# A change to a kernel

A Trainium2 kernel in Tile for eight cores. Each change is traced through the code before it is run; then its result is given, and at the end why.

## The inputs

From the reference program:

~~~python
kernel_name = 'mk_rec_standalone_d1_rec_r8_242de6'
_drawn_inputs = setup_float32
def setup_float32(seed: int=0):
    np.random.seed(seed)
    _w = jnp.asarray
    def _rec_inputs():
        import jax
        import jax.numpy as jnp
        _rk = jax.random.key(0)
        r_x = -0.000718957 + 1.00057 * jax.random.normal(jax.random.fold_in(_rk, 1), (512, 40, 32), jnp.float32)
        return r_x
    r_x = _rec_inputs()
    def _L0_rec_setup():
        import jax, jax.numpy as jnp
        import numpy as np
        B, F0, D = (256, 40, 32)
        LAYER0, LAYER1 = (128, 128)
        key = jax.random.key(0)
        k1, k2, k3 = jax.random.split(key, 3)
        x = jax.random.normal(k1, (B, F0, D), dtype=jnp.float32)
        W0 = jax.random.normal(k2, (F0, F0, LAYER0), dtype=jnp.float32) * 0.05
        b0 = jnp.zeros((LAYER0,), dtype=jnp.float32)
        W1 = jax.random.normal(k3, (F0, LAYER0 // 2, LAYER1), dtype=jnp.float32) * 0.05
        b1 = jnp.zeros((LAYER1,), dtype=jnp.float32)
        return {'x': x, 'W0': W0, 'b0': b0, 'W1': W1, 'b1': b1}
    _L0_rec_all = _L0_rec_setup()
    _L0_rec_in = {k: v for k, v in _L0_rec_all.items() if k in ('W0', 'b0', 'W1', 'b1')}
    del _L0_rec_all
    return {'r_x': r_x, 'L0_rec_W0': _L0_rec_in['W0'], 'L0_rec_b0': _L0_rec_in['b0'], 'L0_rec_W1': _L0_rec_in['W1'], 'L0_rec_b1': _L0_rec_in['b1']}
def setup_float32(seed=0):
    import zlib
    import numpy as np
    out = dict(_drawn_inputs(seed))
    spreads = {'L0_rec_b0': (0.0, 0.312), 'L0_rec_b1': (0.0, 0.1)}
    factors = {}
    for name, (base, spread) in spreads.items():
        noise = np.random.default_rng([zlib.crc32(name.encode()), seed]).standard_normal(out[name].shape)
        drawn = base * np.exp(spread * noise) if base else spread * noise
        out[name] = jnp.asarray(drawn.astype(out[name].dtype))
    for name, factor in factors.items():
        out[name] = (out[name] * factor).astype(out[name].dtype)
    return out
def setup_inputs():
    return {k: jnp.asarray(v).astype(jnp.bfloat16) for k, v in setup_float32(0).items()}
~~~

## The kernel

This version passes the check below.

~~~python
from contextlib import ExitStack
import numpy as np
import ml_dtypes
from concourse import bass, mybir
BF = mybir.dt.bfloat16
F32 = mybir.dt.float32
ACTF = mybir.ActivationFunctionType
ALU = mybir.AluOpType
AX = mybir.AxisListType
F, D, R = 40, 32, 128
NB = 64
CHUNKS = [8, 16, 16, 16, 8]
STARTS = [0, 8, 24, 40, 56]
NT = 7
KR = 120
GD = (1, 8, 15)
GN = (7, 7, 6)
def input_shard_spec():
    return {"r_x": (("core_a", "core_b", "hbm"), None, None)}
def _pairs():
    rows = {}
    for g in range(3):
        for t in range(GN[g]):
            for p in range(39):
                rows[t, 40 * g + p] = divmod(41 * p + GD[g] + t, 40)
    for i in range(F):
        rows[6, 80 + i] = (i, i)
    assert len({frozenset(r) for r in rows.values()}) == 820
    return rows
def _consts():
    sel = np.zeros((104, 4, 128), np.float32)
    cd = np.zeros((128, NT, 56), np.float32)
    for (t, p), (i, j) in _pairs().items():
        base = 64 * (t % 2)
        sel[base + i, t // 2, p] = 1.0
        sel[base + j, t // 2, p] = 1.0
        if i == j:
            cd[p, t, 16 + i] = 2.0
        else:
            cd[p, t, 16 + i] = -1.0
            cd[p, t, 16 + j] = -1.0
    for p in range(64, 80):
        cd[p, 6, p - 64] = 1.0
    selh = np.zeros((128, 4, 128), np.float32)
    for p in range(128):
        for J in range(4):
            selh[4 * (p % 16) + J, J, p] = 1.0
    ident = np.eye(128, dtype=np.float32)
    bf = ml_dtypes.bfloat16
    return (sel.astype(bf).reshape(104, -1),
            np.concatenate([cd.reshape(128, -1), selh.reshape(128, -1), ident], 1).astype(bf))
def _ap(t, offset, dims):
    return bass.AP(tensor=t.tensor, offset=t.offset + offset, ap=[list(d) for d in dims])
def kernel(tc, ins, outs):
    nc = tc.nc
    x, w0, b0, w1, b1 = (ins[k][:] for k in ("r_x", "L0_rec_W0", "L0_rec_b0", "L0_rec_W1", "L0_rec_b1"))
    w0_rows = w0.rearrange("i j s -> (i j) s")
    out = outs[0][:, :].rearrange("(r p) f -> p r f", r=8)
    c_sel, c_rest = _consts()
    d_sel = nc.inline_tensor(c_sel, name="c_sel")
    d_rest = nc.inline_tensor(c_rest, name="c_rest")
    NC = len(CHUNKS)
    ncol = [nb * D for nb in CHUNKS]
    colsl = [slice(s * D, (s + nb) * D) for s, nb in zip(STARTS, CHUNKS)]
    bsl = [slice(s, s + nb) for s, nb in zip(STARTS, CHUNKS)]
    rw = lambda r: r * R
    LO = 1386
    SCR = 2360 - LO
    with (
        tc.sbuf_pool(name="const", bufs=1) as cp,
        tc.sbuf_pool(name="work", bufs=2) as wp,
        tc.tile_pool(name="scr", bufs=1, space=bass.MemoryType.DRAM) as dp,
        tc.psum_pool(name="ps_a", bufs=2) as pa,
        tc.psum_pool(name="ps_b", bufs=1) as pb,
        tc.psum_pool(name="ps_c", bufs=2) as pc,
        ExitStack() as late,
    ):
        xd = [dp.tile([F, n], BF, name=f"xd{c}") for c, n in enumerate(ncol)]
        hd = [dp.tile([64, n], BF, name=f"hd{c}") for c, n in enumerate(ncol)]
        wd = dp.tile([SCR, R], BF, name="wd")
        sel = cp.tile([104, 4, 128], BF, name="sel")
        rest = cp.tile([128, NT * 56 + 512 + 128], BF, name="rest")
        cd = rest[:, 0:NT * 56].rearrange("p (t m) -> p t m", t=NT)
        selh = rest[:, NT * 56:NT * 56 + 512].rearrange("p (j m) -> p j m", j=4)
        ident = rest[:, NT * 56 + 512:]
        xt = [cp.tile([104, n], BF, name=f"xt{c}") for c, n in enumerate((256, 512, 1280))]
        wn = cp.tile([KR, NT, 128], BF, name="wn")
        wt = cp.tile([KR, NT, 128], BF, name="wt")
        v = cp.tile([KR, NT, 128], BF, name="v")
        w1s = [cp.tile([128, 4, 128], BF, name=f"w1s{i}") for i in range(5)]
        bias_b = cp.tile([128, 2], BF, name="bias_b")
        bias = cp.tile([128, 2], F32, name="bias")
        xa = [cp.tile([128, 5, n], BF, name=f"xa{c}") for c, n in enumerate(ncol)]
        ysum0 = cp.tile([128, NB], BF, name="ysum0")
        ysum1 = cp.tile([128, NB], BF, name="ysum1")
        junk = cp.tile([128, 512], BF, name="junk")
        def xcols(c):
            return (xt[c], slice(0, ncol[c])) if c < 2 else (xt[2], slice(colsl[c].start - 768, colsl[c].stop - 768))
        late.enter_context(tc.manual_schedule())
        def load_x(e, t, b_lo, nb, part):
            e.dma_start(out=xt[t][part:part + F, :].rearrange("p (b d) -> p b d", d=D),
                        in_=_ap(x, b_lo * F * D, [[D, F], [F * D, nb], [1, D]]))
        def load_xd(e, c):
            e.dma_start(out=xd[c][:].rearrange("i (b d) -> i b d", d=D),
                        in_=_ap(x, STARTS[c] * F * D, [[D, F], [F * D, CHUNKS[c]], [1, D]]))
        def load_xa(e, c):
            e.dma_start(out=xa[c][:].rearrange("p i n -> p (i n)"),
                        in_=xd[c][:].rearrange("(a i) n -> a (i n)", i=5)[:, None, :].to_broadcast([8, 16, 5 * ncol[c]]))
        def upper(e, g):
            e.dma_start(out=wn[40 * g:40 * g + 39, 0:GN[g], :].rearrange("p t s -> p (t s)"),
                        in_=_ap(w0, rw(GD[g]), [[rw(41), 39], [1, rw(GN[g])]]))
        def lower(e, g):
            n = 40 - GD[g] - GN[g] + 1
            e.dma_start(out=wt[40 * g:40 * g + n, 0:GN[g], :],
                        in_=_ap(w0, rw(40 * GD[g]), [[rw(41), n], [rw(40), GN[g]], [1, R]]))
        def lower_wrapped(e, g):
            n = 40 - GD[g] - GN[g] + 1
            e.dma_start(out=wt[40 * g + n:40 * g + 39, 0:GN[g], :],
                        in_=_ap(wd[:], rw(40 * GD[g] + 41 * n - LO), [[rw(41), 39 - n], [rw(40), GN[g]], [1, R]]))
        def load_w1(e, i):
            e.dma_start(out=w1s[i][:].rearrange("p j s -> p (j s)"),
                        in_=_ap(w1, rw(64 * i), [[rw(320), 8], [rw(4), 16], [1, 4 * R]]))
        sp_, ac, po = nc.sync, nc.scalar, nc.gpsimd
        nc.vector.memset(wn[:], 0.0)
        nc.vector.memset(wt[:], 0.0)
        nc.vector.memset(junk[:], 0.0)
        sp_.dma_start(out=wd[1599 - LO:SCR, :], in_=w0_rows[0:SCR - 1599 + LO, :])
        ac.dma_start(out=wd[0:1599 - LO, :], in_=w0_rows[LO:1599, :])
        load_x(sp_, 0, 0, 8, 0)
        ac.dma_start(out=sel[:].rearrange("p t m -> p (t m)"), in_=d_sel[:, :])
        load_x(sp_, 0, 0, 8, 64)
        ac.dma_start(out=rest[:], in_=d_rest[:, :])
        upper(po, 0)
        upper(po, 1)
        upper(po, 2)
        po.dma_start(out=wn[80:120, 6, :], in_=_ap(w0, 0, [[rw(41), 40], [1, R]]))
        lower(sp_, 0)
        lower(po, 1)
        lower(po, 2)
        lower_wrapped(sp_, 0)
        lower_wrapped(sp_, 1)
        lower_wrapped(sp_, 2)
        load_xd(po, 0)
        load_x(sp_, 1, 8, 16, 0)
        load_x(sp_, 1, 8, 16, 64)
        with nc.allow_non_contiguous_dma(reason="biases"):
            po.dma_start(out=bias_b[:, 0:1], in_=_ap(b0, 0, [[1, 128], [1, 1]]))
        load_xa(sp_, 0)
        load_w1(po, 0)
        load_w1(sp_, 1)
        load_xd(po, 1)
        load_w1(sp_, 2)
        load_w1(po, 3)
        load_w1(sp_, 4)
        load_xd(po, 2)
        load_xa(sp_, 1)
        with nc.allow_non_contiguous_dma(reason="biases"):
            po.dma_start(out=bias_b[:, 1:2], in_=_ap(b1, 0, [[1, 128], [1, 1]]))
        load_x(sp_, 2, 24, 40, 0)
        load_x(sp_, 2, 24, 40, 64)
        load_xd(po, 3)
        load_xd(po, 4)
        for c in (2, 3, 4):
            load_xa(po, c)
        z, r0, h0, h1, hr, sps = {}, {}, {}, {}, {}, {}
        def sums(c, half_):
            if half_ == 0:
                z[c] = wp.tile([128, NT, ncol[c]], BF, name="z")
            xs, cs = xcols(c)
            for t in range(4 * half_, min(4 * half_ + 4, NT)):
                if t % 2 == 0:
                    sps[c, t // 2] = pa.tile([128, 2, 512], F32, name="sp", tag="sp")
                base = 64 * (t % 2)
                nc.tensor.matmul(sps[c, t // 2][:, t % 2, :ncol[c]], lhsT=sel[base:base + F, t // 2, :],
                                 rhs=xs[base:base + F, cs], start=True, stop=True)
        def squares(c, k):
            m = min(2, NT - 2 * k)
            nc.scalar.activation(z[c][:, 2 * k:2 * k + m, :], sps[c, k][:, 0:m, :ncol[c]], ACTF.Square)
        def layer0(c):
            h0[c] = pb.tile([128, 512], F32, name="h0", tag="h0")
            for t in range(NT):
                nc.tensor.matmul(h0[c][:, :ncol[c]], lhsT=v[:, t, :], rhs=z[c][0:KR, t, :], start=t == 0, stop=t == NT - 1)
        def relu0(c):
            r0[c] = wp.tile([128, ncol[c]], BF, name="r0")
            nc.scalar.activation(r0[c][:], h0[c][:, :ncol[c]], ACTF.Relu, bias=bias[:, 0:1], scale=0.5)
        def spread_mm(c):
            hr[c] = wp.tile([128, 4, ncol[c]], BF, name="hr", bufs=3)
            for k in range(2):
                if ncol[c] == 256:
                    sps[c, "h", k] = pc.tile([128, 2, 256], F32, name="sph", tag="h1")
                else:
                    sps[c, "h", k] = pa.tile([128, 2, 512], F32, name="sp", tag="sp")
                for q in range(2):
                    nc.tensor.matmul(sps[c, "h", k][:, q, :ncol[c]], lhsT=selh[0:64, 2 * k + q, :], rhs=r0[c][0:64, :], start=True, stop=True)
        def spread_cp(c, k, e):
            (e.copy if e is nc.scalar else e.tensor_copy)(hr[c][:, 2 * k:2 * k + 2, :], sps[c, "h", k][:, :, :ncol[c]])
        def spread_dma(c):
            hr[c] = wp.tile([128, 4, ncol[c]], BF, name="hr", bufs=3)
            nc.sync.dma_start(out=hd[c][:], in_=r0[c][0:64, :])
            nc.sync.dma_start(out=hr[c][:].rearrange("p j n -> p (j n)"),
                              in_=hd[c][:].rearrange("(b j) n -> b (j n)", j=4)[None, :, :].to_broadcast([8, 16, 4 * ncol[c]]))
        def reduce_d(dst, src):
            with nc.allow_low_precision("sums are accumulated in fp32 and rounded once"):
                nc.vector.tensor_reduce(dst, src.rearrange("p (b d) -> p b d", d=D), axis=AX.X, op=ALU.add)
        def red0(c):
            reduce_d(ysum0[64:128, bsl[c]], r0[c][64:128, :])
        def layer1(c, i):
            if i == 0:
                h1[c] = pc.tile([128, 512], F32, name="h1", tag="h1")
            n = ncol[c]
            z1 = wp.tile([128, 4, n], BF, name="z1", bufs=6)
            nc.vector.tensor_mul(z1[:], hr[c][:], xa[c][:, i, None, :].to_broadcast([128, 4, n]))
            for J in range(4):
                nc.tensor.matmul(h1[c][:, :n], lhsT=w1s[i][:, J, :], rhs=z1[:, J, :], start=(i, J) == (0, 0), stop=(i, J) == (4, 3))
        def relu1(c):
            r0[c, 1] = wp.tile([128, ncol[c]], BF, name="r1")
            nc.scalar.activation(r0[c, 1][:], h1[c][:, :ncol[c]], ACTF.Relu, bias=bias[:, 1:2])
        def red1(c):
            reduce_d(ysum1[:, bsl[c]], r0[c, 1][:])
        def send(lo, hi, k):
            n = hi - lo
            yp = pb.tile([n, 192], F32, name="yp", tag="misc")
            nc.tensor.matmul(yp[:, 0:64], lhsT=ysum0[64:128, lo:hi], rhs=ident[64:128, 64:128], start=True, stop=True)
            nc.tensor.matmul(yp[:, 64:192], lhsT=ysum1[:, lo:hi], rhs=ident[:, :], start=True, stop=True)
            nc.vector.tensor_copy(mine[k][:], yp[:])
            cc.remote_dma_broadcast_einops(every[k][:], mine[k][:], remote_sem=cc.sems[k], repeat="R p f -> S p R f")
        def store(lo, hi, k):
            cc.wait_inc(cc.sems[k], 16, acquire=[every[k][:]])
            nc.sync.dma_start(out=out[lo:hi], in_=every[k][:])
        warm = pb.tile([128, 512], F32, name="warm", tag="h0")
        def keep_warm(k):
            for _ in range(k):
                nc.tensor.matmul(warm[:], lhsT=junk[:, 0:128], rhs=junk[:], start=True, stop=True)
        keep_warm(6)
        dps = pb.tile([128, 128], F32, name="dps", tag="misc")
        nc.scalar.activation(junk[:, 0:1], junk[:, 1:2], ACTF.Square)
        sums(0, 0)
        squares(0, 0)
        squares(0, 1)
        keep_warm(2)
        sums(0, 1)
        keep_warm(2)
        squares(0, 2)
        squares(0, 3)
        sums(1, 0)
        squares(1, 0)
        squares(1, 1)
        nc.vector.tensor_copy(bias[:, 0:1], bias_b[:, 0:1])
        nc.vector.tensor_add(v[:], wn[:], wt[:])
        for t in range(NT):
            nc.tensor.matmul(dps[64:120, :], lhsT=cd[0:KR, t, :], rhs=v[:, t, :], start=t == 0, stop=t == NT - 1)
        nc.vector.tensor_copy(v[64:120, 6, :], dps[64:120, :])
        layer0(0)
        relu0(0)
        sums(1, 1)
        squares(1, 2)
        spread_mm(0)
        spread_cp(0, 0, nc.vector)
        spread_cp(0, 1, nc.scalar)
        squares(1, 3)
        layer0(1)
        relu0(1)
        for c in range(NC):
            if c == 2:
                every = [cp.tile([56, 8, 192], BF, name="every0"), cp.tile([8, 8, 192], BF, name="every1")]
                mine = [cp.tile([56, 192], BF, name="mine0"), cp.tile([8, 192], BF, name="mine1")]
                cc = late.enter_context(tc.collective(
                    replica_groups=[list(range(8))], shared_outs=[e[:] for e in every], sems=2))
            ahead = c + 2 < NC
            if ahead and c:
                sums(c + 2, 0)
                squares(c + 2, 0)
                squares(c + 2, 1)
            layer1(c, 0)
            if c:
                red1(c - 1)
            layer1(c, 1)
            if c == 0:
                spread_mm(1)
                spread_cp(1, 1, nc.scalar)
            elif ahead:
                sums(c + 2, 1)
                squares(c + 2, 2)
                squares(c + 2, 3)
            layer1(c, 2)
            if c == 0:
                red0(0)
            if c == NC - 1:
                send(0, 56, 0)
            layer1(c, 3)
            if c + 1 < NC:
                red0(c + 1)
            layer1(c, 4)
            if c == 0:
                spread_cp(1, 0, nc.vector)
                nc.vector.tensor_copy(bias[:, 1:2], bias_b[:, 1:2])
                relu1(0)
                sums(2, 0)
                squares(2, 0)
                squares(2, 1)
                sums(2, 1)
                squares(2, 2)
                squares(2, 3)
            if 0 < c < NC - 1:
                relu1(c)
            if ahead:
                layer0(c + 2)
                relu0(c + 2)
                spread_dma(c + 2)
            if c == NC - 1:
                store(0, 56, 0)
        relu1(NC - 1)
        red1(NC - 1)
        send(56, 64, 1)
        store(56, 64, 1)
~~~

## The check

Each version is built for the chip and then run in the instruction-level simulator with its race detector on. The run must end, and the outputs must be finite and agree with the reference within bounds. A version can fail by a data race, a semaphore race, a deadlock, NaN or inf, wrong values, a read of memory that it has not written, or a refusal by the build. The simulator fills memory that was never written with NaN and refuses most reads of bytes that still belong to an earlier tile. Tile gives a tile its slot at its first write; tiles of one tag take their slots in the order in which the code first writes them, while other ready work may be reordered; a deadlock over slots is found when the kernel is built. The race detector takes semaphore waits and drains, with what follows from them, as order. Queue order serves between TensorE's matmuls and transposes, except in the row-tile case below; on another engine it does not order a compute instruction's write after an earlier compute instruction's read, whatever the distance. It also counts as data races, when nothing orders them, two engines on one PSUM bank and 32-partition quadrant, reads included; two matmuls from different row tiles of one tiling mode into one bank and quadrant; and two Pool instructions in which different Q7 cores both read or both write the same 16 partitions, the cores being counted from each operand's start partition. A wait on an engine's compute instruction covers its earlier compute instructions. Most reads of SBUF or PSUM bytes last written under another tensor's name are refused, padding included.

## Change 1, to the kernel above

~~~diff
--- before.py
+++ after.py
@@ -9,8 +9,9 @@
 AX = mybir.AxisListType
 F, D, R = 40, 32, 128
 NB = 64
-CHUNKS = [8, 16, 16, 16, 8]
-STARTS = [0, 8, 24, 40, 56]
+CHUNKS = [8, 8, 16, 16, 8, 8]
+STARTS = [sum(CHUNKS[:c]) for c in range(len(CHUNKS))]
+BY_PE = 3
 NT = 7
 KR = 120
 GD = (1, 8, 15)
@@ -41,14 +42,15 @@
             cd[p, t, 16 + j] = -1.0
     for p in range(64, 80):
         cd[p, 6, p - 64] = 1.0
-    selh = np.zeros((128, 4, 128), np.float32)
+    selh = np.zeros((64, 4, 128), np.float32)
     for p in range(128):
         for J in range(4):
             selh[4 * (p % 16) + J, J, p] = 1.0
     ident = np.eye(128, dtype=np.float32)
     bf = ml_dtypes.bfloat16
     return (sel.astype(bf).reshape(104, -1),
-            np.concatenate([cd.reshape(128, -1), selh.reshape(128, -1), ident], 1).astype(bf))
+            np.concatenate([cd.reshape(128, -1), ident], 1).astype(bf),
+            selh.astype(bf).reshape(64, -1))
 def _ap(t, offset, dims):
     return bass.AP(tensor=t.tensor, offset=t.offset + offset, ap=[list(d) for d in dims])
 def kernel(tc, ins, outs):
@@ -56,9 +58,10 @@
     x, w0, b0, w1, b1 = (ins[k][:] for k in ("r_x", "L0_rec_W0", "L0_rec_b0", "L0_rec_W1", "L0_rec_b1"))
     w0_rows = w0.rearrange("i j s -> (i j) s")
     out = outs[0][:, :].rearrange("(r p) f -> p r f", r=8)
-    c_sel, c_rest = _consts()
+    c_sel, c_rest, c_selh = _consts()
     d_sel = nc.inline_tensor(c_sel, name="c_sel")
     d_rest = nc.inline_tensor(c_rest, name="c_rest")
+    d_selh = nc.inline_tensor(c_selh, name="c_selh")
     NC = len(CHUNKS)
     ncol = [nb * D for nb in CHUNKS]
     colsl = [slice(s * D, (s + nb) * D) for s, nb in zip(STARTS, CHUNKS)]
@@ -79,11 +82,11 @@
         hd = [dp.tile([64, n], BF, name=f"hd{c}") for c, n in enumerate(ncol)]
         wd = dp.tile([SCR, R], BF, name="wd")
         sel = cp.tile([104, 4, 128], BF, name="sel")
-        rest = cp.tile([128, NT * 56 + 512 + 128], BF, name="rest")
+        rest = cp.tile([128, NT * 56 + 128], BF, name="rest")
         cd = rest[:, 0:NT * 56].rearrange("p (t m) -> p t m", t=NT)
-        selh = rest[:, NT * 56:NT * 56 + 512].rearrange("p (j m) -> p j m", j=4)
-        ident = rest[:, NT * 56 + 512:]
-        xt = [cp.tile([104, n], BF, name=f"xt{c}") for c, n in enumerate((256, 512, 1280))]
+        ident = rest[:, NT * 56:]
+        selh = cp.tile([64, 4, 128], BF, name="selh")
+        xt = [cp.tile([104, n], BF, name=f"xt{c}") for c, n in enumerate((ncol[0], ncol[1], sum(ncol[2:])))]
         wn = cp.tile([KR, NT, 128], BF, name="wn")
         wt = cp.tile([KR, NT, 128], BF, name="wt")
         v = cp.tile([KR, NT, 128], BF, name="v")
@@ -95,7 +98,7 @@
         ysum1 = cp.tile([128, NB], BF, name="ysum1")
         junk = cp.tile([128, 512], BF, name="junk")
         def xcols(c):
-            return (xt[c], slice(0, ncol[c])) if c < 2 else (xt[2], slice(colsl[c].start - 768, colsl[c].stop - 768))
+            return (xt[c], slice(0, ncol[c])) if c < 2 else (xt[2], slice(colsl[c].start - colsl[2].start, colsl[c].stop - colsl[2].start))
         late.enter_context(tc.manual_schedule())
         def load_x(e, t, b_lo, nb, part):
             e.dma_start(out=xt[t][part:part + F, :].rearrange("p (b d) -> p b d", d=D),
@@ -126,9 +129,9 @@
         nc.vector.memset(junk[:], 0.0)
         sp_.dma_start(out=wd[1599 - LO:SCR, :], in_=w0_rows[0:SCR - 1599 + LO, :])
         ac.dma_start(out=wd[0:1599 - LO, :], in_=w0_rows[LO:1599, :])
-        load_x(sp_, 0, 0, 8, 0)
+        load_x(sp_, 0, 0, CHUNKS[0], 0)
         ac.dma_start(out=sel[:].rearrange("p t m -> p (t m)"), in_=d_sel[:, :])
-        load_x(sp_, 0, 0, 8, 64)
+        load_x(sp_, 0, 0, CHUNKS[0], 64)
         ac.dma_start(out=rest[:], in_=d_rest[:, :])
         upper(po, 0)
         upper(po, 1)
@@ -141,8 +144,9 @@
         lower_wrapped(sp_, 1)
         lower_wrapped(sp_, 2)
         load_xd(po, 0)
-        load_x(sp_, 1, 8, 16, 0)
-        load_x(sp_, 1, 8, 16, 64)
+        load_x(sp_, 1, STARTS[1], CHUNKS[1], 0)
+        load_x(sp_, 1, STARTS[1], CHUNKS[1], 64)
+        sp_.dma_start(out=selh[:].rearrange("p j m -> p (j m)"), in_=d_selh[:, :])
         with nc.allow_non_contiguous_dma(reason="biases"):
             po.dma_start(out=bias_b[:, 0:1], in_=_ap(b0, 0, [[1, 128], [1, 1]]))
         load_xa(sp_, 0)
@@ -156,11 +160,11 @@
         load_xa(sp_, 1)
         with nc.allow_non_contiguous_dma(reason="biases"):
             po.dma_start(out=bias_b[:, 1:2], in_=_ap(b1, 0, [[1, 128], [1, 1]]))
-        load_x(sp_, 2, 24, 40, 0)
-        load_x(sp_, 2, 24, 40, 64)
-        load_xd(po, 3)
-        load_xd(po, 4)
-        for c in (2, 3, 4):
+        load_x(sp_, 2, STARTS[2], NB - STARTS[2], 0)
+        load_x(sp_, 2, STARTS[2], NB - STARTS[2], 64)
+        for c in range(3, NC):
+            load_xd(po, c)
+        for c in range(2, NC):
             load_xa(po, c)
         z, r0, h0, h1, hr, sps = {}, {}, {}, {}, {}, {}
         def sums(c, half_):
@@ -185,15 +189,21 @@
             nc.scalar.activation(r0[c][:], h0[c][:, :ncol[c]], ACTF.Relu, bias=bias[:, 0:1], scale=0.5)
         def spread_mm(c):
             hr[c] = wp.tile([128, 4, ncol[c]], BF, name="hr", bufs=3)
+            n = ncol[c]
             for k in range(2):
-                if ncol[c] == 256:
-                    sps[c, "h", k] = pc.tile([128, 2, 256], F32, name="sph", tag="h1")
+                if c == 0:
+                    ps = pc.tile([128, 2, n], F32, name="sph", tag="h1")[:]
+                elif n <= 256:
+                    if k == 0:
+                        both = pa.tile([128, 4, 256], F32, name="sp", tag="sp")
+                    ps = both[:, 2 * k:2 * k + 2, :n]
                 else:
-                    sps[c, "h", k] = pa.tile([128, 2, 512], F32, name="sp", tag="sp")
+                    ps = pa.tile([128, 2, 512], F32, name="sp", tag="sp")[:, :, :n]
+                sps[c, "h", k] = ps
                 for q in range(2):
-                    nc.tensor.matmul(sps[c, "h", k][:, q, :ncol[c]], lhsT=selh[0:64, 2 * k + q, :], rhs=r0[c][0:64, :], start=True, stop=True)
+                    nc.tensor.matmul(ps[:, q, :], lhsT=selh[:, 2 * k + q, :], rhs=r0[c][0:64, :], start=True, stop=True)
         def spread_cp(c, k, e):
-            (e.copy if e is nc.scalar else e.tensor_copy)(hr[c][:, 2 * k:2 * k + 2, :], sps[c, "h", k][:, :, :ncol[c]])
+            (e.copy if e is nc.scalar else e.tensor_copy)(hr[c][:, 2 * k:2 * k + 2, :], sps[c, "h", k])
         def spread_dma(c):
             hr[c] = wp.tile([128, 4, ncol[c]], BF, name="hr", bufs=3)
             nc.sync.dma_start(out=hd[c][:], in_=r0[c][0:64, :])
@@ -242,74 +252,72 @@
         keep_warm(2)
         squares(0, 2)
         squares(0, 3)
+        nc.vector.tensor_add(v[:], wn[:], wt[:])
+        nc.vector.tensor_copy(bias[:, 0:1], bias_b[:, 0:1])
+        for t in range(NT):
+            nc.tensor.matmul(dps[64:120, :], lhsT=cd[0:KR, t, :], rhs=v[:, t, :], start=t == 0, stop=t == NT - 1)
+        nc.vector.tensor_copy(v[64:120, 6, :], dps[64:120, :])
         sums(1, 0)
         squares(1, 0)
         squares(1, 1)
-        nc.vector.tensor_copy(bias[:, 0:1], bias_b[:, 0:1])
-        nc.vector.tensor_add(v[:], wn[:], wt[:])
-        for t in range(NT):
-            nc.tensor.matmul(dps[64:120, :], lhsT=cd[0:KR, t, :], rhs=v[:, t, :], start=t == 0, stop=t == NT - 1)
-        nc.vector.tensor_copy(v[64:120, 6, :], dps[64:120, :])
         layer0(0)
         relu0(0)
         sums(1, 1)
         squares(1, 2)
+        squares(1, 3)
         spread_mm(0)
         spread_cp(0, 0, nc.vector)
         spread_cp(0, 1, nc.scalar)
-        squares(1, 3)
         layer0(1)
         relu0(1)
         for c in range(NC):
             if c == 2:
-                every = [cp.tile([56, 8, 192], BF, name="every0"), cp.tile([8, 8, 192], BF, name="every1")]
-                mine = [cp.tile([56, 192], BF, name="mine0"), cp.tile([8, 192], BF, name="mine1")]
+                last = STARTS[NC - 1]
+                every = [cp.tile([n, 8, 192], BF, name=f"every{n}") for n in (last, NB - last)]
+                mine = [cp.tile([n, 192], BF, name=f"mine{n}") for n in (last, NB - last)]
                 cc = late.enter_context(tc.collective(
                     replica_groups=[list(range(8))], shared_outs=[e[:] for e in every], sems=2))
             ahead = c + 2 < NC
-            if ahead and c:
+            if ahead:
                 sums(c + 2, 0)
                 squares(c + 2, 0)
+                if c == 0:
+                    spread_mm(1)
+                    spread_cp(1, 0, nc.scalar)
+                    spread_cp(1, 1, nc.scalar)
                 squares(c + 2, 1)
             layer1(c, 0)
             if c:
                 red1(c - 1)
             layer1(c, 1)
-            if c == 0:
-                spread_mm(1)
-                spread_cp(1, 1, nc.scalar)
-            elif ahead:
+            if ahead:
                 sums(c + 2, 1)
                 squares(c + 2, 2)
                 squares(c + 2, 3)
             layer1(c, 2)
-            if c == 0:
-                red0(0)
+            red0(c)
             if c == NC - 1:
-                send(0, 56, 0)
+                send(0, last, 0)
             layer1(c, 3)
-            if c + 1 < NC:
-                red0(c + 1)
-            layer1(c, 4)
-            if c == 0:
-                spread_cp(1, 0, nc.vector)
-                nc.vector.tensor_copy(bias[:, 1:2], bias_b[:, 1:2])
-                relu1(0)
-                sums(2, 0)
-                squares(2, 0)
-                squares(2, 1)
-                sums(2, 1)
-                squares(2, 2)
-                squares(2, 3)
-            if 0 < c < NC - 1:
-                relu1(c)
-            if ahead:
+            if ahead and c:
                 layer0(c + 2)
                 relu0(c + 2)
-                spread_dma(c + 2)
+                if c + 2 >= BY_PE:
+                    spread_dma(c + 2)
+            layer1(c, 4)
+            if c < NC - 1:
+                relu1(c)
+            if c == 0:
+                nc.vector.tensor_copy(bias[:, 1:2], bias_b[:, 1:2])
+                layer0(2)
+                relu0(2)
+            if ahead and c + 2 < BY_PE:
+                spread_mm(c + 2)
+                spread_cp(c + 2, 0, nc.vector)
+                spread_cp(c + 2, 1, nc.scalar)
             if c == NC - 1:
-                store(0, 56, 0)
+                store(0, last, 0)
         relu1(NC - 1)
         red1(NC - 1)
-        send(56, 64, 1)
-        store(56, 64, 1)
+        send(last, NB, 1)
+        store(last, NB, 1)
~~~

### Trace

1. Diff, in order.
 - `CHUNKS`/`STARTS`/`BY_PE`: six chunks `[8,8,16,16,8,8]`, starts 0, 8, 16, 32, 48, 56.
 - `_consts`, `rest`, `selh`: `selh` becomes its own [64,4,128] tile, DRAM constant and DMA; `rest` shrinks.
 - `xt`, `xcols`, `load_x`: widths 256, 256, 1536.
 - `load_xd`/`load_xa`: loops to `NC`.
 - `spread_mm`/`spread_cp`: new PSUM views, tags "h1" and "sp".
 - Prologue: `v` and `dps` move before `sums(1, 0)`; `squares(1, 3)` before `spread_mm(0)`.
 - Main loop: `spread_mm(1)` between squares of chunk 2; `red0(c)` per trip; `layer0`/`relu0` earlier; `relu1(c)` now under `c < NC - 1`, with the `bias[:, 1:2]` copy after it; `every`/`mine` sized by `last`.

2. Columns. `ncol = [256,256,512,512,256,256]`, total 2048. `xt[2]` holds 48·32 = 1536, and `load_x(sp_, 2, 16, 48, ...)` fills exactly that. `xcols(2)` gives 0:512, `xcols(5)` gives 1792−512 = 1280 to 1536. In bounds. `xd` has writers for 0, 1, 2 as before and 3 to 5 in the loop. `xa` 0 and 1 load on sync, 2 to 5 on Pool, each after its `xd` load in code.

3. Constants. `selh` rows reach 4·15+3 = 63, so 64 rows suffice. The whole tile is written by `sp_.dma_start(out=selh[:]...` before `spread_mm(0)`. lhsT and rhs `r0[c][0:64, :]` both start at partition 0 with 64 rows. `rest` is 392+128 columns, and `ident = rest[:, NT * 56:]` is 128 wide. Per partition, `rest` loses 1024 bytes and `selh` takes 1024, so SBUF use does not grow there; `xt` and `xa` totals are unchanged.

4. PSUM banks. "sp" is 4 KiB in both shapes ([128,2,512] and [128,4,256]), two buffers, four banks. "h0" one, "misc" one, "h1" two. Total eight. In `both`, `2 * k:2 * k + 2` with 256 columns fills bank k with two complete single-matmul groups. A second `start=True` clears only bits in its bank, and the Trainium skill's PSUM page says data stays. Neither group accumulates, so nothing is lost.
 `both` is created at k = 0 and used at k = 1 of the same call, so the name is bound. The chunk 0 view is [128,2,256], 2 KiB, one bank.

5. Can the "sp" slots deadlock at c = 0? `sums(2, 0)` takes both slots for k0 and k1. `squares(2, 0)` frees the first; `both` of `spread_mm(1)` takes it. Its rhs `r0[1]` comes from `relu0(1)`, earlier on ACT. Then ACT runs both `spread_cp(1, ...)` and `squares(2, 1)`. `sums(2, 1)` writes k2 after `both` is released by the copies and k3 after `squares(2, 1)`'s release: PE waits only on ACT work already earlier in code. `squares(2, 2)`, `squares(2, 3)` follow. At the trip's end `spread_mm(2)` takes two [128,2,512] slots; its copies on VectorE and ACT free them before `sums(3, 0)` at c = 1. No cycle.

6. Other tags.
 - `z` (two): z[2] needs `layer0(0)`, prologue; z[3] at c = 1 needs `layer0(1)`, prologue; z[4] at c = 2 needs `layer0(2)`, issued in trip 0; z[5] at c = 3 needs `layer0(3)`, trip 1.
 - `r0` (two): r0[2] needs `red0(0)` and `spread_mm(0)`, both earlier; r0[3] at c = 1 comes after `red0(1)`; r0[5] at c = 3 after `red0(3)`.
 - `hr` (three): hr[3] needs hr[0], consumed in trip 0; hr[5] at c = 3 needs hr[2], consumed in trip 2.
 - "h1": two `sph` tiles, then h1[0], h1[1]; h1[2] waits for `relu1(0)`, issued in trip 0.
 - "h0": `warm` ends before `layer0(0)`; h0[2] waits for `relu0(1)`; later ones follow likewise.
 - "misc": `dps` is read by the `v[64:120, 6, :]` copy long before the first `yp`.
 These orders are acyclic.

7. Prologue. `v` is added, `dps` built, and `v[64:120, 6, :]` rewritten before `layer0(0)`. `bias[:, 0:1]` is copied before `relu0(0)`. `squares(1, 3)` precedes `layer0(1)`. Every reader has its writer ahead of it.

8. Reductions and sends. At c = 5, `send(0, 56, 0)` comes after `red0(0)` to `red0(5)` and after `red1(4)`, which sits behind `layer1(5, 0)`. So `ysum0[..., 0:56]` and `ysum1[:, 0:56]` are complete. `red1(4)` needs `relu1(4)`, issued in trip 4 by `if c < NC - 1`. The final pair uses columns 56 to 64 after `red1(5)`. Sizes of `every` are [56,8,192] and [8,8,192] as before, and each semaphore keeps one broadcast and one `wait_inc` of 16.

9. Bias column 1. `relu1` reads `bias=bias[:, 1:2]`. Who writes it before the first `relu1`? `bias` is an F32 tile allocated in "const". The only writes to it are `nc.vector.tensor_copy(bias[:, 0:1], bias_b[:, 0:1])` in the prologue, and `nc.vector.tensor_copy(bias[:, 1:2], bias_b[:, 1:2])`. No memset covers it; the DMAs write `bias_b`, a different BF tile.
 In the old trip 0 the code said the column 1 copy and then `relu1(0)`. In the new trip 0, after `layer1(c, 4)`:
 `if c < NC - 1: relu1(c)` runs with c = 0, and only then `if c == 0: nc.vector.tensor_copy(bias[:, 1:2], ...)`.

10. Could dependency tracking repair that order? Dependencies follow the traced order of accesses: the ACT read of column 1 is traced first, so the later VectorE copy is a write after a read and must wait for it. That makes the pair ordered, hence not a race, but ordered the wrong way round. `tc.manual_schedule()` gives no line that moves the copy forward, and slot reuse does not matter since `bias` has one tile. The read by `relu1(0)` on column 1 therefore meets bytes never written, on every schedule. Column 0 is written but is a different four bytes in each partition.

11. Effect. The simulator holds NaN there, so if the read were let through, `func(scale * in + bias)` would get a NaN bias in all 128 partitions for chunk 0. `r1` of chunk 0, `ysum1[:, 0:8]` and rows 0 to 8 of the output would depend on it. Later trips read the written bias. Trips 1 to 4 and the final `relu1(5)` are sound.

12. Weighing. Buffers, slots, shapes and send order closed. The one fault is certain: `relu1(0)` reads `bias[:, 1:2]` ahead of its only writer. It is met first as a read of unwritten memory; NaN in the output would be its consequence, and could be the form in which it is reported. A race is excluded because the later copy is ordered after the read. The forecast is a failure by reading never-written memory.

Verdict before the run: it reads memory that it has not written, or goes out of bounds (chance of passing: 3 in 100).

### Result

The version read memory that it had not written, or went out of bounds.

~~~text
concourse.bass_interp.WorkerFailure: Worker process crashed during simulation: 1 (exit code 1), 2 (exit code 1), 3 (exit code 1), 4 (exit code 1), 5 (exit code 1), 6 (exit code 1), 7 (exit code 1), 8 (exit code 1)
Worker 1 raised RuntimeError: Attempt to read data for sbuf tensor bias_139 (id: 21) accessed memory that's uninitialized
(The other workers' errors are in this exception's `raised`, and on stderr.)
~~~

## Trying a fix

Steps 9 and 10 found it: `bias_139` in Worker 1's message is the F32 tile `bias`, and the unwritten bytes are column 1, read by `relu1(0)` ahead of its copy. All eight workers, 1 to 8, crash alike, since every core runs the same code.

~~~diff
--- before.py
+++ after.py
@@ -306,8 +306,9 @@
                     spread_dma(c + 2)
             layer1(c, 4)
+            if c == 0:
+                nc.vector.tensor_copy(bias[:, 1:2], bias_b[:, 1:2])
             if c < NC - 1:
                 relu1(c)
             if c == 0:
-                nc.vector.tensor_copy(bias[:, 1:2], bias_b[:, 1:2])
                 layer0(2)
                 relu0(2)
~~~

The copy of column 1 now precedes `relu1(0)` in code, so the ACT read waits for the VectorE write; later trips read the same bytes. No tile, slot or space total changes. The copy needs only the `b1` DMA, issued in the prologue, so no wait cycle arises. What remains is a fault that the early stop hid, in the new `both` tile or the send; the recount of those closes. Chance of passing: 92 in 100.

The patched version passed the check.

The run confirms that tracing the copy of column 1 ahead of `relu1(0)` cures the fault, and that no second fault of the kinds checked lay behind it; the patched version was not run on a chip. The patch gives up no part of the change and adds only the order that the read needs. The copy could also stand anywhere earlier after the load into `bias_b[:, 1:2]`, for instance before `layer1(c, 4)` in trip 0.

## Why change 1 failed

The deciding rule is that most reads of memory never written are refused, this read of a bias operand among them; it comes from the check. Before the change, trip 0 traced the copy just ahead of `relu1(0)`, and that order alone protected the read.

A chip would be harmed too: by the Trainium skill's page "ScalarE: Activation LUTs", ACTIVATE computes `func(scale * in + bias)`, so whatever bytes stood in column 1 would enter chunk 0's `r1` and its sums, giving wrong output rows unless those bytes happened to hold the right bias (not run).

The trace in hindsight. The forecast was right, and steps 9 and 10 decided it. One detail of step 11 is wrong as worded: it names "rows 0 to 8 of the output", but `out` is `outs[0]` rearranged by `"(r p) f -> p r f"` with r=8, so batch rows 0 to 7 count within each core's block of 64 rows, and the rows touched are 64r to 64r + 7 for every core r. The fault and the forecast do not rest on it. The result settles the doubt in step 12 over the form of the report: the read itself was refused. The slot and bank reasoning of steps 4 to 6 agrees with the patched version, which keeps those lines and passed.

To carry over. When a trip's tail is reordered in a Tile kernel, check for each moved read, bias operands included, that the write whose value it needs is traced before it; between a read and a write of the same bytes of a tile Tile keeps the traced order, right or wrong.
